# Six-layer model: attentions, state-space mixer, soft mixture of experts, quantised MLP

A Trainium2 kernel in raw Bass, and a series of changes to it. Each change is traced through the code, then its result is given.

The kernel keeps the residual `k.X` in SBUF and runs six layers over it, each with scoped buffers. Engines are ordered by hand: `Stage.by` attaches an increment to an issued instruction and returns a mark, `k.wait` makes an engine wait for marks, and `k.bank_free` holds the mark that frees each PSUM bank. In `mixer`, a convolution and a projection yield `delta`, B and C; `spread` broadcasts B and C rows into `Bb` and `Cb`. The 64 units (two halves, four channel tiles, eight state pairs) pass through `prepare`, `recur` and `total`: ScalarE and GpSimd build decays and inputs, VectorE scans and multiplies by C, and TensorE sums the states in bank 4 or 5. A generator, advanced by `fill_in`, interleaves the context projection of a later layer on banks 2, 3, 6 and 7.

## The inputs

The reference program's inputs, by name, type and shape:

~~~text
x: float32 [4, 256, 256]
ctx_1024: float32 [4, 4096, 256]
mask_BxSxS2_ik1: int32 [4, 256, 4096]
L0_xattn_Wq: float32 [1024, 256]
L0_xattn_bq: float32 [1024]
L0_xattn_Wk: float32 [1024, 256]
L0_xattn_bk: float32 [1024]
L0_xattn_Wv: float32 [1024, 256]
L0_xattn_bv: float32 [1024]
L0_xattn_Wo: float32 [256, 1024]
L0_xattn_bo: float32 [256]
L0_attn_in_w: float32 [1024, 256]
L0_attn_conv_w: float32 [512, 1, 4]
L0_attn_conv_b: float32 [512]
L0_attn_xproj_w: float32 [48, 512]
L0_attn_dt_w: float32 [512, 16]
L0_attn_dt_b: float32 [512]
L0_attn_A_log: float32 [512, 16]
L0_attn_D: float32 [512]
L0_attn_out_w: float32 [256, 512]
L0_ffn_norm_gamma: float32 [256]
L0_ffn_slot_norm_gamma: float32 [256]
L0_ffn_slot_embeds: float32 [8, 128, 256]
L0_ffn_w1: float32 [8, 256, 1024]
L0_ffn_b1: float32 [8, 1024]
L0_ffn_w2: float32 [8, 1024, 256]
L0_ffn_b2: float32 [8, 256]
L1_xattn_Wq: float32 [256, 256]
L1_xattn_bq: float32 [256]
L1_xattn_Wk: float32 [256, 256]
L1_xattn_bk: float32 [256]
L1_xattn_Wv: float32 [256, 256]
L1_xattn_bv: float32 [256]
L1_xattn_Wo: float32 [256, 256]
L1_xattn_bo: float32 [256]
L1_attn_Wq: float32 [256, 256]
L1_attn_bq: float32 [256]
L1_attn_Wk: float32 [256, 256]
L1_attn_bk: float32 [256]
L1_attn_Wv: float32 [256, 256]
L1_attn_bv: float32 [256]
L1_attn_Wo: float32 [256, 256]
L1_attn_bo: float32 [256]
L1_ffn_w_gate: float32 [768, 256]
L1_ffn_w_up: float32 [768, 256]
L1_ffn_w_down: float32 [256, 768]
~~~

## The kernel

This version passes the check below. Parts that the changes do not touch are left out, as marked.

~~~python
from contextlib import ExitStack
import concourse.bass as bass
from concourse import mybir
F32 = mybir.dt.float32
F32R = mybir.dt.float32r
BF16 = mybir.dt.bfloat16
I32 = mybir.dt.int32
ALU = mybir.AluOpType
ACT = mybir.ActivationFunctionType
AX = mybir.AxisListType
RED = bass.bass_isa.ReduceOp
P = 128
BANK = 512
B = 4
S = 256
D = 256
S2 = 4096
KD = D // P
QT = S // P
NT = B * QT
TOK = B * S
LN_EPS = 1e-5
XN_DH = 16
XN_HEADS = 4
XN_GROUPS = D // XN_DH // XN_HEADS
class Stage:
    def __init__(self, k, name):
        self.sem = k.ctx.enter_context(k.nc.semaphore(name))
        self.count = 0
    def by(self, instruction, step=1):
        instruction.then_inc(self.sem, step)
        self.count += step
        return (self, self.count)
class Kernel:
    def __init__(self, nc, ctx, dram, out):
        self.nc, self.ctx, self.dram, self.out = nc, ctx, dram, out
        self.seen = {}
        self.pe, self.act, self.dve, self.pool, self.sp = nc.tensor, nc.scalar, nc.vector, nc.gpsimd, nc.sync
        self.stages = {}
    def sb(self, name, shape, dt=F32, *, scope=None):
        return (scope or self.ctx).enter_context(self.nc.sbuf_tensor(name, shape, dt))
    def stage(self, name):
        if name not in self.stages:
            self.stages[name] = Stage(self, name)
        return self.stages[name]
    def load(self, name, dst, src, queue=None, after=()):
        queue = queue or self.sp
        self.wait(queue, *after)
        return self.stage(name).by(queue.dma_start(dst, src), 16)
    def wait(self, engine, *marks):
        for mark in marks:
            if mark is None:
                continue
            stage, value = mark
            if self.seen.get((id(engine), stage), 0) < value:
                engine.wait_ge(stage.sem, value)
                self.seen[(id(engine), stage)] = value
def setup(k):
    k.X = k.sb("x_residual", [P, NT, D])
    k.PS = k.ctx.enter_context(k.nc.psum_tensor("psum", [P, 8, BANK], F32))
# ... lines 61 to 70 left out
    cleared = consts.by(k.pool.memset(k.eps[:], LN_EPS))
    k.wait(k.pool, cleared)
    k.consts_ready = consts.by(k.pool.affine_select(
        out=k.ident[:], in_=k.ident[:], compare_op=ALU.not_equal, fill=1.0, base=0, pattern=[[-1, P]],
# ... lines 75 to 83 left out
def transposed(k, name, src, marks, dst, banks):
    done_pe, done = k.stage(f"{name}_pe"), []
    n = 0
    for g in range(NT // 4):
        both = []
        for c in range(KD):
            bank = banks[n % len(banks)]
            k.wait(k.pe, k.bank_free[bank])
            for j in range(4):
                k.wait(k.pe, marks[4 * g + j])
                last = k.pe.transpose(k.PS[:, bank, j * P:(j + 1) * P], src[:, 4 * g + j, c * P:(c + 1) * P],
                                      k.ident[:])
            there = done_pe.by(last)
            out = dst[:, c, 4 * g * P:4 * (g + 1) * P]
# ... lines 98 to 103 left out
            k.bank_free[bank] = mark
            both.append(mark)
            n += 1
        done.append(both)
    return done
def layer_norm(k, banks):
    ln = k.stage("ln_dve")
    for t in range(NT):
        k.wait(k.dve, k.x_ready[t])
        stats = ln.by(k.dve.bn_stats(k.stats[:, t, :], k.X[:, t, :]))
    k.wait(k.dve, stats)
    for t in range(NT):
        var = ln.by(k.dve.bn_aggr(k.mv[:, t, :], k.stats[:, t, :]))
    k.wait(k.act, var)
    root = k.stage("ln_act").by(k.act.activation(k.std[:], k.mv[:, :, 1], ACT.Sqrt, bias=k.eps[:, 0:1]))
    k.wait(k.dve, root)
    rstd = ln.by(k.dve.reciprocal(k.rstd[:], k.std[:]))
    k.wait(k.dve, rstd, var)
    k.y_ready = [ln.by(k.dve.tensor_scalar(k.Y[:, t, :], k.X[:, t, :], k.mv[:, t, 0:1], k.rstd[:, t:t + 1],
                                           ALU.subtract, ALU.mult)) for t in range(NT)]
    k.yt_ready = transposed(k, "yt", k.Y, k.y_ready, k.YT, banks)
def cross_attention_wide(k):
    DH, MASKED = 1024, -2.0 ** 15
    HK, CH = DH // P, S2 // BANK
    JC = BANK // P
    PIECES = 4
    scale = DH ** -0.5
    d = k.dram
    with ExitStack() as scope:
        def sb(name, shape, dt=F32):
            return k.sb("xw_" + name, shape, dt, scope=scope)
# ... lines 135 to 139 left out
        E = sb("scores", [P, 2, S2])
        wq, wk, wv, wo = (E[:, n // 2, n % 2 * HK * D:(n % 2 + 1) * HK * D].rearrange("p (k d) -> p k d", k=HK)
                          for n in range(4))
        ET = sb("weights_transposed", [P, 2, JC, P])
        A, M = sb("a", [P, KD, D]), sb("m", [P, KD, D])
        cq, u = sb("cq", [P, KD]), sb("u", [P, KD])
        small = sb("small", [P, 2, NT])
        fill = sb("fill", [P, NT])
        rowC = sb("row_constant", [P, D])
        qT = sb("q_folded", [P, KD, TOK])
        neg, total, rinv = sb("neg_max", [P, NT]), sb("sum", [P, NT]), sb("rsum", [P, NT])
        peaks, sums = sb("chunk_peaks", [P, 2, CH]), sb("piece_sums", [P, 2, PIECES])
# ... lines 152 to 154 left out
        for name, tile in (("L0_xattn_Wq", wq), ("L0_xattn_Wk", wk)):
            w_in.append(k.load("xw_" + name, tile, d[name].rearrange("(k p) d -> p k d", p=P)))
        for name, tile in (("L0_xattn_bq", bq), ("L0_xattn_bk", bk), ("L0_xattn_bv", bv)):
            w_in.append(k.load("xw_" + name, tile[:], d[name], k.act))
        bo_in = k.load("xw_bo", bo[:], d["L0_xattn_bo"].rearrange("(a d) -> a d", a=1).partition_broadcast(P), k.act)
        ct_in, cn_in, mask_in = {}, {}, {}
        def load_ctxT(b, c, after=()):
            ct_in[b, c] = k.load(f"xw_ctxT{c}", ctxT[:, c, :, :],
                                 d["ctxT"][b].rearrange("(k p) s -> p k s", p=P)[:, :, c * BANK:(c + 1) * BANK],
                                 after=after)
        def load_ctxN(b, c, after=()):
            cn_in[b, c] = k.load(f"xw_ctxN{c}", ctxN[:, c, :, :],
                                 d["ctx_1024"][b, c * BANK:(c + 1) * BANK, :].rearrange("(j p) d -> p j d", p=P),
                                 after=after)
        def load_mask(i, after=()):
            mask_in[i] = k.load(f"xw_mask{i % 2}", mask[:, i % 2, :],
                                d["mask_BxSxS2_ik1"][i // QT, (i % QT) * P:(i % QT + 1) * P, :], after=after)
# ... lines 172 to 185 left out
        def folded(bank, left, right, out, after):
            k.wait(k.pe, k.bank_free[bank], *after)
            for c in range(KD):
                for h in range(HK):
                    last = k.pe.matmul(k.PS[:, bank, c * D:(c + 1) * D], left[:, h, c * P:(c + 1) * P], right[:, h, :],
                                       start=(h == 0), stop=(h == HK - 1))
            there = pe.by(last)
            k.wait(k.dve, there)
            k.bank_free[bank] = prep.by(k.dve.tensor_copy(out[:], k.PS[:, bank, :].rearrange("p (c n) -> p c n", c=KD)))
            return k.bank_free[bank]
# ... lines 196 to 208 left out
        n = 0
        for half in range(TOK // BANK):
            for c in range(KD):
                bank = 6 + n % 2
# ... lines 213 to 226 left out
        k.wait(k.dve, pe.by(last), vec_done)
        c_done = k.bank_free[5] = prep.by(k.dve.tensor_scalar(small[:, 0, :], k.PS[:, 5, 0:NT], beta[:, 0:1], -scale,
                                                              ALU.add, ALU.mult))
        k.wait(k.dve, c_done)
        fill_done = prep.by(k.dve.tensor_scalar(fill[:], small[:, 0, :], MASKED, None, ALU.add))
        M_done = folded(4, wv, wo, M, (wv_in, wo_in))
        k.wait(k.pe, k.bank_free[5], wide)
        for h in range(HK):
            last = k.pe.matmul(k.PS[:, 5, 0:D], bvB[:, h, :], wo[:, h, :], start=(h == 0), stop=(h == HK - 1))
        k.wait(k.dve, pe.by(last), bo_in)
        row = k.bank_free[5] = prep.by(k.dve.tensor_tensor(rowC[:], k.PS[:, 5, 0:D], bo[:], ALU.add))
        k.wait(k.pool, row, k.y_ready[NT - 1])
        plus = k.stage("xw_plus_pool")
        x_plus = [plus.by(k.pool.tensor_tensor(k.X[:, t, :], k.X[:, t, :], rowC[:], ALU.add)) for t in range(NT)]
        s_pe, s_dve, s_act = k.stage("xw_scores_pe"), k.stage("xw_scores_dve"), k.stage("xw_fill_act")
        t_pe, e_act = k.stage("xw_transposed_pe"), k.stage("xw_exp_act")
        t_act, t_dve = k.stage("xw_et_act"), k.stage("xw_et_dve")
        z_pe, z_act, z_dve = k.stage("xw_z_pe"), k.stage("xw_z_act"), k.stage("xw_z_dve")
        E_free, exp_done, scores_read = [A_done, row], {}, {}
        peaks_done, peak_done, exp_piece = {}, {}, {}
        S_BANKS, T_BANKS, Z_BANK, ZT_BANK, O_BANK = (0, 1, 2), (3, 4), 5, 6, 7
        ET_free = [None, None]
        count = {"s": 0, "t": 0}
        def scores(i):
            b = i // QT
            k.wait(k.act, E_free[i % 2], fill_done)
            filled = s_act.by(k.act.activation(E[:, i % 2, :], k.zero[:, 0:1].to_broadcast([P, S2]), ACT.Identity,
                                               bias=fill[:, i:i + 1]))
            for c in range(CH):
# ... lines 256 to 261 left out
                there = s_pe.by(last)
                if i % QT == QT - 1 and b + 1 < B:
                    load_ctxT(b + 1, c, after=(there,))
                k.wait(k.dve, there, filled, mask_in[i])
# ... lines 266 to 272 left out
        def exponentials(i, piece):
            if piece == 0:
                k.wait(k.dve, peaks_done[i])
                peak_done[i] = s_dve.by(k.dve.tensor_reduce(neg[:, i:i + 1], peaks[:, i % 2, :], AX.X, ALU.max,
                                                            negate=True))
            k.wait(k.act, peak_done[i], scores_read.get(i - 2))
            part = E[:, i % 2, piece * S2 // PIECES:(piece + 1) * S2 // PIECES]
            exp_done[i] = exp_piece[i, piece] = e_act.by(k.act.activation(
                part, part, ACT.Exp, bias=neg[:, i:i + 1], accum_out=sums[:, i % 2, piece:piece + 1]))
        def reciprocal_sum(i):
            k.wait(k.dve, exp_done[i])
            k.wait(k.dve, s_dve.by(k.dve.tensor_reduce(total[:, i:i + 1], sums[:, i % 2, :], AX.X, ALU.add)))
            scores_read[i] = s_dve.by(k.dve.reciprocal(rinv[:, i:i + 1], total[:, i:i + 1]))
        def weighted(i):
            b = i // QT
            et_ready = {}
            def turn(c):
                bank, slot = T_BANKS[c % 2], c % 2
                k.wait(k.pe, k.bank_free[bank], exp_piece[i, c * PIECES // CH])
                for j in range(JC):
                    at = c * BANK + j * P
                    last = k.pe.transpose(k.PS[:, bank, j * P:(j + 1) * P], E[:, i % 2, at:at + P], k.ident[:])
                there = t_pe.by(last)
                if c == CH - 1:
# ... lines 297 to 303 left out
            for c in range(CH):
# ... lines 305 to 307 left out
                for j in range(JC):
                    last = k.pe.matmul(k.PS[:, Z_BANK, 0:D], ET[:, c % 2, j, :], ctxN[:, c, j, :],
                                       start=(c + j == 0), stop=(c == CH - 1 and j == JC - 1))
                there = ET_free[c % 2] = z_pe.by(last)
                if i % QT == QT - 1 and b + 1 < B:
                    load_ctxN(b + 1, c, after=(there,))
                if i + 1 < NT and c >= CH - 2 - PIECES and c < CH - 2:
                    exponentials(i + 1, c - (CH - 2 - PIECES))
                if c == 1:
# ... lines 317 to 320 left out
            for c in range(KD):
                last = k.pe.transpose(k.PS[:, ZT_BANK, c * P:(c + 1) * P], z[:, c * P:(c + 1) * P], k.ident[:])
            z_free[0] = z_pe.by(last)
            k.wait(k.dve, z_free[0], zt_free[0])
# ... lines 325 to 331 left out
            k.x_ready[i] = k.bank_free[O_BANK] = z_dve.by(
                k.dve.tensor_tensor(k.X[:, i, :], k.X[:, i, :], k.PS[:, O_BANK, 0:D], ALU.add))
        z_free, zt_free = [None], [None]
        for i in range(NT):
# ... lines 336 to 343 left out
def mixer(k):
    DI, N, RANK, TAPS = 512, 16, 16, 4
    DT, PAD = DI // P, TAPS - 1
    HALF = 2 * S
    NQ = 2
    NU = N // NQ
    DECAYS, STATES = 3, 5
    AHEAD, BEHIND = 2, 2
    d = k.dram
    with ExitStack() as scope:
        def sb(name, shape, dt=F32):
            return k.sb("mx_" + name, shape, dt, scope=scope)
        out_w = sb("out_w", [P, DT, D])
        conv_w, conv_b = sb("conv_w", [P, DT, TAPS]), sb("conv_b", [P, DT])
        dt_w, dt_b = sb("dt_w", [P, DI]), sb("dt_b", [P, DT])
        A, skip = sb("a", [P, DT, N]), sb("skip", [P, DT])
        Bb, Cb = sb("b_all_channels", [P, N, HALF]), sb("c_all_channels", [P, N, HALF])
        in_w = Bb[:].rearrange("p n t -> p (n t)")[:, 0:2 * KD * DI].rearrange("p (k n) -> p k n", k=KD)
        xproj = Bb[:, N - 1, :].rearrange("p (k n) -> p k n", k=DT)
        xpad = Cb[:].rearrange("p n t -> p (n t)")[:, 0:2 * B * (PAD + S)].rearrange("p (a b s) -> p a b s", a=2, b=B)
        U = sb("u", [P, DT, TOK])
        gate = [k.Y[:].rearrange("p t d -> p (t d)")[:, i * TOK:(i + 1) * TOK] for i in range(2)]
        gate += [k.YT[:, 0, :], k.YT[:, 1, :]]
        delta = sb("delta", [P, DT, TOK])
        du = sb("du", [P, 2, HALF])
        xdbl = sb("dt_b_c", [P, TOK])
        decay, state = sb("decay", [P, DECAYS, NQ, HALF]), sb("state", [P, STATES, NQ, HALF])
        clear = k.stage("mx_clear")
        clear.by(k.pool.memset(xproj, 0.0))
        clear.by(k.pool.memset(dt_w[:], 0.0))
        cleared = clear.by(k.pool.memset(xpad[:, :, :, 0:PAD], 0.0))
        in_ready = k.load("mx_in_w", in_w, d["L0_attn_in_wT"].rearrange("(k p) n -> p k n", p=P))
        small = []
        for name, tile in (("conv_w", conv_w), ("conv_b", conv_b), ("dt_b", dt_b), ("D", skip), ("A_log", A)):
            small.append(k.load("mx_" + name, tile[:], d["L0_attn_" + name], k.act))
        small.append(k.load("mx_xproj", xproj[:, :, 0:RANK + 2 * N], d["L0_attn_xproj_wT"].rearrange(
            "(k p) n -> p k n", p=P), after=(cleared,)))
        small.append(k.load("mx_dt_w", dt_w[0:RANK, :], d["L0_attn_dt_wT"]))
        out_ready = k.load("mx_out_w", out_w[:], d["L0_attn_out_wT"].rearrange("(k p) n -> p k n", p=P))
        layer_norm(k, [0, 1, 2, 3])
        pe, act, dve, pool = (k.stage("mx_" + n) for n in ("pe", "act", "dve", "pool"))
        turn = [0]
        def bank():
            turn[0] += 1
            return (0, 1, 4, 5)[turn[0] % 4]
        context = context_projection(k, sb, (2, 3, 6, 7))
        def fill_in(pieces):
            for _ in range(pieces):
                next(context, None)
        xpad_free = [None, None]
        u_ready, gate_ready = [], []
        yt = [m for half in k.yt_ready for m in half]
        for m in range(2 * DT):
            slot = m % 2
            copied, held = [], []
            for half in range(2):
                b = bank()
                held.append(b)
                k.wait(k.pe, in_ready, k.bank_free[b], *yt)
                for kd in range(KD):
# ... lines 404 to 406 left out
                if m < DT:
                    k.wait(k.act, there, cleared, xpad_free[slot])
                    k.bank_free[b] = act.by(k.act.copy(xpad[:, slot, 2 * half:2 * half + 2, PAD:],
                                                       k.PS[:, b, :].rearrange("p (b s) -> p b s", b=2)))
                    copied.append(k.bank_free[b])
            if m == 2 * DT - 2:
                late = held
# ... lines 414 to 416 left out
                gates = [(m, half, held[half]) for half in range(2)]
            if m == 2 * DT - 1:
                gates = [(m - 1, half, late[half]) for half in range(2)] + gates
            for mm, half, b in gates:
                k.wait(k.act, there)
                k.bank_free[b] = act.by(k.act.activation(gate[mm - DT][:, half * BANK:(half + 1) * BANK],
                                                         k.PS[:, b, :], ACT.Silu))
                gate_ready.append(k.bank_free[b])
            if m < DT:
                u = U[:, m, :].rearrange("p (b s) -> p b s", b=B)
                k.wait(k.dve, *copied, *small)
                tap = dve.by(k.dve.tensor_scalar(u, xpad[:, slot, :, 0:S], conv_w[:, m, 0:1], conv_b[:, m:m + 1],
                                                 ALU.mult, ALU.add))
                for j in range(1, TAPS):
                    k.wait(k.dve, tap)
                    tap = dve.by(k.dve.scalar_tensor_tensor(u, xpad[:, slot, :, j:j + S], conv_w[:, m, j:j + 1], u,
                                                            ALU.mult, ALU.add))
                xpad_free[slot] = tap
                k.wait(k.act, tap)
                u_ready.append(act.by(k.act.activation(U[:, m, :], U[:, m, :], ACT.Silu)))
                fill_in(2)
        fill_in(4)
        for half in range(2):
            b = bank()
            k.wait(k.pe, k.bank_free[b], *u_ready, *small)
            for m in range(DT):
                last = k.pe.matmul(k.PS[:, b, :], xproj[:, m, :], U[:, m, half * BANK:(half + 1) * BANK],
                                   start=(m == 0), stop=(m == DT - 1))
            k.wait(k.dve, pe.by(last))
            xdbl_ready = k.bank_free[b] = dve.by(k.dve.tensor_copy(xdbl[:, half * BANK:(half + 1) * BANK],
                                                                   k.PS[:, b, :]))
        k.wait(k.act, *small)
        k.wait(k.dve, act.by(k.act.activation(A[:], A[:], ACT.Exp)))
        A_ready = dve.by(k.dve.tensor_scalar(A[:], A[:], -1.0, None, ALU.mult))
        delta_ready = []
        for m in range(DT):
            lo = 4 * (m % 2)
            fill_in(2)
            e, w, lw = (Cb[:, N - 2 * (3 * (m % 2) + i + 1):N - 2 * (3 * (m % 2) + i), :].rearrange("p a t -> p (a t)")
                        for i in range(3))
            x = k.PS[:, lo:lo + 2, :].rearrange("p a t -> p (a t)")
            k.wait(k.pe, k.bank_free[lo], k.bank_free[lo + 1], xdbl_ready)
            for half in range(2):
                last = k.pe.matmul(k.PS[:, lo + half, :], dt_w[:, m * P:(m + 1) * P],
                                   xdbl[:, half * BANK:(half + 1) * BANK], start=True, stop=True)
            there = pe.by(last)
            k.wait(k.act, there, *delta_ready[m - 2:m - 1])
            size = act.by(k.act.activation(e, x, ACT.Abs, bias=dt_b[:, m:m + 1]))
            k.wait(k.act, size)
            e_done = act.by(k.act.activation(e, e, ACT.Exp, scale=-1.0))
            k.wait(k.dve, there, size)
            relu = dve.by(k.dve.tensor_scalar(delta[:, m, :], x, dt_b[:, m:m + 1], 0.0, ALU.add, ALU.max))
            k.bank_free[lo] = k.bank_free[lo + 1] = relu
            k.wait(k.dve, e_done)
            w_done = dve.by(k.dve.tensor_scalar(w, e, 1.0, None, ALU.add))
            k.wait(k.act, w_done)
            ln_done = act.by(k.act.activation(lw, w, ACT.Ln))
            k.wait(k.dve, ln_done, w_done)
            rest = dve.by(k.dve.scalar_tensor_tensor(w, w, 1.0, e, ALU.subtract, ALU.subtract))
            k.wait(k.dve, rest, relu)
            full = dve.by(k.dve.tensor_tensor(lw, lw, w, ALU.subtract))
            k.wait(k.dve, full)
            delta_ready.append(dve.by(k.dve.tensor_tensor(delta[:, m, :], delta[:, m, :], lw, ALU.add)))
        spread_pe, spread_act = k.stage("mx_spread_pe"), k.stage("mx_spread_act")
        decay_act, decay_pool = k.stage("mx_decay_act"), k.stage("mx_decay_pool")
        in_pool, scan_dve, out_dve = k.stage("mx_in_pool"), k.stage("mx_scan_dve"), k.stage("mx_out_dve")
        sum_pe, gated = k.stage("mx_sum_pe"), k.stage("mx_gated_dve")
        spread_ready, in_used, out_used = {}, {}, {}
        def spread(half, q):
            for n in range(q * NQ, (q + 1) * NQ):
                for row, dst, used in ((RANK + n, Bb, in_used.get(q)), (RANK + N + n, Cb, out_used.get(q))):
                    b = turn[0] % 2
                    turn[0] += 1
                    k.wait(k.pe, k.bank_free[b], xdbl_ready)
                    there = spread_pe.by(k.pe.matmul(k.PS[:, b, :], k.ident[:, row:row + 1].to_broadcast([P, P]),
                                                     xdbl[:, half * HALF:(half + 1) * HALF], start=True, stop=True))
                    k.wait(k.act, there, used, *delta_ready)
                    spread_ready[half, q] = k.bank_free[b] = spread_act.by(k.act.copy(dst[:, n, :], k.PS[:, b, :]))
        units = [(half, m, q) for half in range(2) for m in range(DT) for q in range(NU)]
        decay_free, state_free, du_ready, decay_ready = [None] * DECAYS, [None] * STATES, {}, {}
        in_done, C_ready, G_ready = {}, {}, {}
        def prepare(i):
            half, m, q = units[i]
            tokens = slice(half * HALF, (half + 1) * HALF)
            if q == 0:
                k.wait(k.pool, delta_ready[m], *u_ready, in_done.get(i - NU - 1))
                du_ready[half, m] = in_pool.by(k.pool.tensor_tensor(du[:, m % 2, :], delta[:, m, tokens],
                                                                    U[:, m, tokens], ALU.mult))
            k.wait(k.act, A_ready, delta_ready[m], delta_ready[-1], decay_free[i % DECAYS])
            for j in range(NQ):
                exped = decay_act.by(k.act.activation(decay[:, i % DECAYS, j, :], delta[:, m, tokens], ACT.Exp,
                                                      scale=A[:, m, q * NQ + j:q * NQ + j + 1]))
            k.wait(k.pool, exped)
            starts = decay[:, i % DECAYS, :, :].rearrange("p n (b s) -> p n b s", b=2)[:, :, :, 0]
            decay_ready[i] = decay_pool.by(k.pool.memset(starts, 0.0))
            k.wait(k.pool, du_ready[half, m], spread_ready[half, q], state_free[i % STATES])
            in_done[i] = in_used[q] = in_pool.by(k.pool.tensor_tensor(
                state[:, i % STATES, :, :], du[:, m % 2, None, :].to_broadcast([P, NQ, HALF]),
                Bb[:, q * NQ:(q + 1) * NQ, :], ALU.mult))
        def recur(i):
            half, m, q = units[i]
            h = state[:, i % STATES, :, :]
            flat = h.rearrange("p n t -> p (n t)")
            k.wait(k.dve, in_done[i], decay_ready[i])
            scanned = scan_dve.by(k.dve.tensor_tensor_scan(flat, decay[:, i % DECAYS, :, :].rearrange("p n t -> p (n t)"),
                                                           flat, 0.0, ALU.mult, ALU.add))
            decay_free[i % DECAYS] = scanned
            k.wait(k.dve, scanned, spread_ready[half, q])
            out = out_used[q] = out_dve.by(k.dve.tensor_tensor(h, h, Cb[:, q * NQ:(q + 1) * NQ, :], ALU.mult))
            C_ready[i] = out
        def total(i):
            half, m, q = units[i]
            out = C_ready[i]
            acc = 4 + (i // NU) % 2
            k.wait(k.pe, out, k.bank_free[acc])
            for j in range(NQ):
                last = k.pe.matmul(k.PS[:, acc, :], k.ident[:], state[:, i % STATES, j, :], start=(q + j == 0),
                                   stop=(q == NU - 1 and j == NQ - 1))
            summed = state_free[i % STATES] = sum_pe.by(last)
            if q == NU - 1:
                tokens = slice(half * HALF, (half + 1) * HALF)
                k.wait(k.dve, summed, du_ready[half, m], *gate_ready)
                y = gated.by(k.dve.scalar_tensor_tensor(U[:, m, tokens], U[:, m, tokens], skip[:, m:m + 1],
                                                        k.PS[:, acc, :], ALU.mult, ALU.add))
                k.bank_free[acc] = y
                k.wait(k.dve, y)
                G_ready[half, m] = gated.by(k.dve.tensor_tensor(U[:, m, tokens], U[:, m, tokens], gate[m][:, tokens],
                                                                ALU.mult))
        for q in range(NU):
            spread(0, q)
        for i in range(-AHEAD, len(units) + BEHIND):
            new = i + AHEAD
            if 0 <= new < len(units):
                if units[new][0] == 1 and units[new][1] == 0:
                    spread(1, units[new][2])
                prepare(new)
            if 0 <= i < len(units):
                fill_in(1)
                recur(i)
                fill_in(1)
            if 0 <= i - BEHIND:
                total(i - BEHIND)
        fill_in(len(units) * 4)
        done = k.stage("mx_out_pe")
        for t in range(NT):
            b = 6 + t % 2
            k.wait(k.pe, out_ready, k.bank_free[b], *(G_ready[t * P // HALF, m] for m in range(DT)))
            for m in range(DT):
                last = k.pe.matmul(k.PS[:, b, 0:D], U[:, m, t * P:(t + 1) * P], out_w[:, m, :], start=(m == 0),
                                   stop=(m == DT - 1))
            k.wait(k.dve, done.by(last))
            k.x_ready[t] = k.bank_free[b] = k.stage("mx_x_dve").by(
                k.dve.tensor_tensor(k.X[:, t, :], k.X[:, t, :], k.PS[:, b, 0:D], ALU.add))
    k.nc.all_engine_barrier()
def soft_moe(k):
    E, HID = 8, 1024
    HM = HID // P
    SLOTS = E * P
    NORM_MIN = 1e-12
    scale = float(D) ** 0.5
    d = k.dram
    with ExitStack() as scope:
        def sb(name, shape, dt=F32):
            return k.sb("moe_" + name, shape, dt, scope=scope)
# ... lines 581 to 585 left out
        b1, b2 = sb("b1", [P, E, HM]), sb("b2", [P, E, D])
        mix, mixT = sb("mix", [P, 2, SLOTS]), sb("mix_transposed", [P, E, TOK])
        mix_neg, mix_sum, mix_r = sb("mix_neg_max", [P, NT]), sb("mix_sum", [P, NT]), sb("mix_rsum", [P, NT])
        fill = sb("fill", [P, 2, TOK])
        fill_neg, fill_sum, fill_r = (sb(n, [P, E, B]) for n in ("fill_neg_max", "fill_sum", "fill_rsum"))
        fillT = sb("fill_transposed", [P, NT, P])
        slot_in = sb("slot_inputs", [P, 2, KD, B * P])
        H = sb("hidden", [P, HM, B * P])
        EO = sb("expert_out", [P, E, B, D])
# ... lines 595 to 601 left out
        def load_expert(e, h_done=None, eo_done=None):
            w1_in[e] = k.load(f"moe_w1_{e % 2}", w1[:, e % 2, :, :],
                              d["L0_ffn_w1"][e].rearrange("(k p) h -> p k h", p=P), after=(h_done,))
            w2_in[e] = k.load(f"moe_w2_{e % 2}", w2[:, e % 2, :, :],
                              d["L0_ffn_w2"][e].rearrange("(k p) n -> p k n", p=P), after=(eo_done,))
# ... lines 607 to 631 left out
        TURN, GO = (4, 5), (6, 7)
        turns, gos, hs = [0], [0], [0]
        def logits(stationary, moving, tile):
            k.wait(k.pe, k.bank_free[0], k.bank_free[1], *ready)
            for half in range(2):
                for kd in range(KD):
                    last = k.pe.matmul(k.PS[:, half, :], stationary[:, kd, tile * P:(tile + 1) * P],
                                       moving[:, kd, half * BANK:(half + 1) * BANK], start=(kd == 0), stop=(kd == KD - 1))
            return pe.by(last), k.PS[:, 0:2, :].rearrange("p a n -> p (a n)")
        def turned(sources, dst, after, dst_free, engine):
# ... lines 642 to 644 left out
            for j, src in enumerate(sources):
                last = k.pe.transpose(k.PS[:, bank, j * P:(j + 1) * P], src, k.ident[:])
            there = pe.by(last)
            k.wait(engine, there, *dst_free)
# ... lines 649 to 656 left out
        def mix_weights(t):
            there, L = logits(k.YT, slotsT, t)
            k.wait(k.dve, there)
            peak = dve.by(k.dve.tensor_reduce(mix_neg[:, t:t + 1], L, AX.X, ALU.max, negate=True))
            k.wait(k.act, peak, mix_free[t % 2])
            exped = act.by(k.act.activation(mix[:, t % 2, :], L, ACT.Exp, bias=mix_neg[:, t:t + 1],
                                            accum_out=mix_sum[:, t:t + 1]))
            k.bank_free[0] = k.bank_free[1] = mixed[t] = exped
            k.wait(k.dve, exped)
            mix_r_ready[t] = dve.by(k.dve.reciprocal(mix_r[:, t:t + 1], mix_sum[:, t:t + 1]))
        mix_r_ready = {}
        def mix_turned(t):
            for g in range(E // 4):
                there, mark = turned([mix[:, t % 2, e * P:(e + 1) * P] for e in range(4 * g, 4 * g + 4)],
                                     mixT[:, 4 * g:4 * g + 4, t * P:(t + 1) * P], (mixed[t],), (), k.dve)
                mixT_ready.append(mark)
            mix_free[t % 2] = there
        fill_free, filled, slot_ready = [None, None], {}, {}
        fillT_free, slot_in_free = [None], [None, None]
        fillT_ready = {}
        def fill_weights(e):
            there, L = logits(slotsT, k.YT, e)
            k.wait(k.dve, there)
            peak = dve.by(k.dve.tensor_reduce(fill_neg[:, e, :], L.rearrange("p (b s) -> p b s", b=B), AX.X, ALU.max,
                                              negate=True))
            k.wait(k.act, peak, fill_free[e % 2])
            for b in range(B):
# ... lines 684 to 691 left out
        def fill_turned(e):
            marks = []
            for g in range(NT // 4):
                there, mark = turned([fill[:, e % 2, t * P:(t + 1) * P] for t in range(4 * g, 4 * g + 4)],
                                     fillT[:, 4 * g:4 * g + 4, :], (filled[e],), (fillT_free[0],), k.dve)
                marks.append(mark)
            fill_free[e % 2] = there
            fillT_ready[e] = marks
# ... lines 700 to 729 left out
        def outputs(e, batches):
            for b in batches:
# ... lines 732 to 740 left out
                EO_ready[e, b] = k.bank_free[bank] = dve.by(k.dve.tensor_tensor(EO[:, e, b, :], k.PS[:, bank, 0:D],
                                                                                b2[:, e, :], ALU.add))
            H_free[0] = there
            return there
# ... lines 745 to 761 left out
        for t in range(NT):
# ... lines 763 to 769 left out
            k.x_ready[t] = k.bank_free[bank] = k.stage("moe_x").by(k.dve.scalar_tensor_tensor(
                k.X[:, t, :], k.PS[:, bank, 0:D], mix_r[:, t:t + 1], k.X[:, t, :], ALU.mult, ALU.add))
    k.nc.all_engine_barrier()
def context_scratch(k):
    dram = k.nc.dram_tensor
    k.K_parts = dram("k_parts", (B, 3, D, S2), BF16, kind="Internal").ap()
    k.V_all = dram("v_all", (B, XN_GROUPS, P, S2 // P, XN_HEADS * XN_DH), F32, kind="Internal").ap()
    k.context_stored = {}
def split_words(k, hi_mark_stage, lo_mark_stage, x, hi, lo, hi_engine, lo_engine, after, free=()):
    k.wait(hi_engine, *after, *free)
    hi_done = hi_mark_stage.by(hi_engine.copy(hi, x) if hi_engine is k.act else hi_engine.tensor_copy(hi, x))
    k.wait(lo_engine, hi_done, *after, *free)
    return hi_done, lo_mark_stage.by(lo_engine.tensor_tensor(lo, x, hi.bitcast(F32), ALU.subtract))
def products(k, out, left, right, **group):
    terms = [(l[i], r[j]) for l, r in zip(left, right) for i, j in ((0, 0), (0, 1), (1, 0))]
    for n, (l, r) in enumerate(terms):
        last = k.pe.matmul(out, l, r, start=(n == 0), stop=(n == len(terms) - 1), **group)
    return last
def context_projection(k, sb, banks):
    CH, JC = S2 // BANK, BANK // P
# ... lines 790 to 796 left out
    V = sb("ctx_v", [P, XN_GROUPS, JC, XN_HEADS * XN_DH])
# ... lines 798 to 800 left out
    pe, act, dve, pool = (k.stage("ctx_" + n) for n in ("pe", "act", "dve", "pool"))
    minus_ready = act.by(k.act.mul(minus[:], k.ident[:], -1.0))
    words = [minus_ready]
    for w, w2 in ((wk, wk2), (wv, wv2)):
# ... lines 805 to 808 left out
    def fetch(i):
        if i >= len(chunks):
            return
        b, c = chunks[i]
        chunk_in[i] = k.load("ctx_chunk", ctxT[:], d["ctxT"][b].rearrange("(k p) s -> p k s", p=P)
                             [:, :, c * BANK:(c + 1) * BANK], after=chunk_free[0])
    def divide(i):
        split[i] = split_words(k, act, pool, ctxT[:], ctx2[:, i % 2, 0, :, :], ctx2[:, i % 2, 1, :, :], k.act, k.pool,
                               (chunk_in[i],), (words_free[i % 2],))
        chunk_free[0] = split[i]
    pending = []
    def advance():
        for steps in list(pending):
            steps.pop(0)()
            if not steps:
                pending.remove(steps)
    def k_piece(i, m, bank):
# ... lines 826 to 830 left out
        def rounded(n, there):
            k.wait(k.act, there, parts_free[slot] if n == 0 else None)
            return act.by(k.act.activation(parts[:, slot, n, :], x, ACT.Identity, bias=bk[:, m:m + 1]))
        state = [rounded(0, there)]
        def next_part(n):
            k.wait(k.pe, state[0])
            left = pe.by(k.pe.matmul(x, minus[:], parts[:, slot, n - 1, :], start=False, stop=True,
                                     skip_group_check=True))
            state[0] = rounded(n, left)
            if n == 2:
                k.bank_free[bank] = state[0]
                parts_free[slot] = k.context_stored["k", b, m, c] = k.load(
                    f"ctx_k_store{slot}", k.K_parts[b, :, m * P:(m + 1) * P, c * BANK:(c + 1) * BANK].rearrange(
                        "a p s -> p a s"), parts[:, slot, :, :], after=(state[0],))
# ... lines 845 to 880 left out
def cross_attention_narrow(k):
    G, HG, DH = XN_GROUPS, XN_HEADS, XN_DH
    W = 32
    KT = S2 // P
    STEPS = KT // 2
    PART_ROWS = 6 * DH
    ROWS = PART_ROWS + 3
    Q_PART, K_PART = (0, 1, 2, 0, 1, 0), (0, 0, 0, 1, 1, 2)
    HALVES = 2
    CH = S2 // BANK
    scale = DH ** -0.5
    d = k.dram
    Qd = k.nc.dram_tensor("q_parts", (3, D, TOK), BF16, kind="Internal").ap()
# ... lines 894 to 898 left out
    with ExitStack() as scope:
        def sb(name, shape, dt=F32):
            return k.sb("xn_" + name, shape, dt, scope=scope)
# ... lines 902 to 904 left out
        Q, K = sb("q_stack", [P, G * HG, TOK], BF16), sb("k_stack", [P, 2, HG, S2], BF16)
# ... lines 906 to 913 left out
        O, OT = sb("o", [P, QT, D]), sb("o_transposed", [P, KD, S])
# ... lines 915 to 928 left out
        def load_keys(n, half, after=()):
            b, g = groups[n]
            cols = slice(half * S2 // HALVES, (half + 1) * S2 // HALVES)
            stored = [k.context_stored["k", b, g * HG * DH // P, c] for c in range(CH)]
            for t in range(6):
                src = k.K_parts[b, K_PART[t], g * HG * DH:(g + 1) * HG * DH, cols].rearrange("(h i) s -> i h s", h=HG)
                K_in[n, half] = k.load(f"xn_keys{n % 2}{half}", K[t * DH:(t + 1) * DH, n % 2, :, cols], src,
                                       after=(*after, *stored))
        def load_values(n):
            b, g = groups[n]
            stored = [k.context_stored["v", b, c] for c in range(CH)]
            V_in[n] = k.load("xn_values", Vin[:], k.V_all[b, g], after=(Vin_free[0], *stored))
            k.wait(k.pool, V_in[n], V_free[n % 2], consts)
            V_ready[n] = Vin_free[0] = k.stage("xn_v_pool").by(k.pool.tensor_copy(
                V[:, n % 2, :, :, 0:DH], Vin[:].rearrange("p t (h n) -> p t h n", h=HG)))
# ... lines 944 to 976 left out
        MAX_BANKS, EXP_BANKS, ACC, MISC = (0, 1, 2), (3, 4, 5), 6, 7
# ... lines 978 to 1049 left out
        O_free, OT_free, sums_free = [None], [None], [None]
        def normalised(n, summed):
            b, g = groups[n]
            V_free[n % 2] = summed
            k.wait(k.act, summed, sums_free[0])
            copied = k.bank_free[ACC] = out_act.by(k.act.copy(sums[:], k.PS[:, ACC, 0:S]))
            k.wait(k.pe, copied, k.bank_free[MISC])
# ... lines 1057 to 1060 left out
            turned = k.PS[:, MISC, 0:QT * P].rearrange("p (q h w) -> p q h w", q=QT, h=HG)
            k.wait(k.dve, out_dve.by(k.dve.reciprocal(rsum[:], turned[:, :, :, DH])))
            for q in range(QT):
                mark = k.bank_free[MISC] = out_dve.by(k.dve.tensor_tensor(
# ... lines 1065 to 1101 left out
        N = len(groups)
# ... lines 1103 to 1124 left out
def causal_attention(k):
    d = k.dram
    scale = D ** -0.5
    HIDDEN = -3.0e38
    with ExitStack() as scope:
        def sb(name, shape, dt=F32):
            return k.sb("ca_" + name, shape, dt, scope=scope)
# ... lines 1132 to 1135 left out
        A, AT = sb("weights", [P, NT, S]), sb("weights_transposed", [P, NT, S])
        neg, total, rsum = sb("neg_max", [P, NT]), sb("sum", [P, NT]), sb("rsum", [P, NT])
        O, OT = sb("o", [P, NT, D]), sb("o_transposed", [P, KD, TOK])
# ... lines 1139 to 1151 left out
        def bank():
            turn[0] += 1
            return turn[0] % 8
# ... lines 1155 to 1224 left out
def quantised_mlp(k):
    I, BLOCK = 768, 32
    IT = I // P
    ROUND = 1.5 * 2.0 ** 23
    W_MAX, A_MAX, U_STEPS, SCALE_MIN = 7.0, 32767.0, 65536.0, 1e-12
    d = k.dram
    with ExitStack() as scope:
        def sb(name, shape, dt=F32):
            return k.sb("ml_" + name, shape, dt, scope=scope)
        w_up, w_gate, w_down = sb("w_up", [P, IT, D]), sb("w_gate", [P, IT, D]), sb("w_down", [P, KD, I])
        upT, gateT, downT = sb("up_t", [P, KD, I]), sb("gate_t", [P, KD, I]), sb("down_t", [P, IT, D])
        NB = IT * D // BLOCK
# ... lines 1237 to 1249 left out
        for n, (w, _) in enumerate(ws):
# ... lines 1251 to 1253 left out
            k.wait(k.dve, w_in[n])
            k.wait(k.dve, wd.by(k.dve.tensor_reduce(s, blocks, AX.X, ALU.max, apply_absolute_value=True)))
            k.wait(k.dve, wd.by(k.dve.tensor_scalar(s, s, 1.0 / W_MAX, SCALE_MIN, ALU.mult, ALU.max)))
            k.wait(k.pool, wd.by(k.dve.reciprocal(r, s)), w_in[n])
            spread = (P, NB, BLOCK)
            k.wait(k.pool, wp.by(k.pool.tensor_tensor(blocks, blocks, r[:, :, None].to_broadcast(spread), ALU.mult)))
            k.wait(k.pool, wp.by(k.pool.tensor_scalar(flat, flat, ROUND, None, ALU.add)))
            k.wait(k.pool, wp.by(k.pool.tensor_scalar(flat, flat, ROUND, W_MAX, ALU.subtract, ALU.min)))
            k.wait(k.pool, wp.by(k.pool.tensor_scalar(flat, flat, -W_MAX - 1.0, None, ALU.max)))
            w_ready.append(wp.by(k.pool.tensor_tensor(blocks, blocks, s[:, :, None].to_broadcast(spread), ALU.mult)))
# ... lines 1264 to 1266 left out
        def bank():
            turn[0] += 1
            return turn[0] % 6
        def turned(w, n, rows, cols, dst):
            marks = []
            for c in range(cols):
# ... lines 1273 to 1301 left out
        def quantise(v, n, ready):
            k.wait(k.act, ready, round_ready)
            mark = act.by(k.act.activation(v, v, ACT.Identity, bias=round_col[:, 0:1], scale=scales[:, n, 1:2]))
            k.wait(k.dve, mark)
            mark = dve.by(k.dve.tensor_scalar(v, v, ROUND, A_MAX, ALU.subtract, ALU.min))
            k.wait(k.dve, mark)
            return dve.by(k.dve.tensor_scalar(v, v, -A_MAX - 1.0, scales[:, n, 0:1], ALU.max, ALU.mult))
# ... lines 1309 to 1370 left out
def store(k):
    done = k.load("x_stored", k.out.rearrange("b (q p) d -> p (b q) d", p=P), k.X[:], after=k.x_ready)
    k.wait(k.sp, done)
LAYERS = [cross_attention_wide, mixer, soft_moe, cross_attention_narrow, causal_attention,
          quantised_mlp]
def program(nc, dram, out, upto=6):
    with ExitStack() as ctx:
        k = Kernel(nc, ctx, dram, out)
        setup(k)
        context_scratch(k)
        for layer in LAYERS[:upto]:
            layer(k)
        store(k)
# ... lines 1384 to 1402 left out
def kernel(**inputs):
# ... lines 1404 to 1407 left out
    dram = {name: nc.dram_tensor("in_" + name, a.shape, mybir.dt.from_np(a.dtype), kind="ExternalInput").ap()
            for name, a in arrays.items()}
    out = nc.dram_tensor("out_x", (B, S, D), F32, kind="ExternalOutput").ap()
# ... lines 1411 to 1414 left out
~~~

## The check

Each version is built for the chip and then run in the instruction-level simulator with its race detector on. The run must end, and the outputs must be finite and agree with the reference within bounds. A version can fail by a data race (a PSUM bank conflict among them), a semaphore race, a deadlock, NaN or inf, wrong values, a read of memory that it has not written, or a refusal by the build. The simulator fills memory that was never written with NaN and refuses most reads of bytes that still belong to an earlier tile.

## Change 1, to the kernel above

~~~diff
--- before.py
+++ after.py
@@ -360,14 +360,17 @@
         Bb, Cb = sb("b_all_channels", [P, N, HALF]), sb("c_all_channels", [P, N, HALF])
         in_w = Bb[:].rearrange("p n t -> p (n t)")[:, 0:2 * KD * DI].rearrange("p (k n) -> p k n", k=KD)
         xproj = Bb[:, N - 1, :].rearrange("p (k n) -> p k n", k=DT)
+        COPY = P // 2
         xpad = Cb[:].rearrange("p n t -> p (n t)")[:, 0:2 * B * (PAD + S)].rearrange("p (a b s) -> p a b s", a=2, b=B)
         U = sb("u", [P, DT, TOK])
         gate = [k.Y[:].rearrange("p t d -> p (t d)")[:, i * TOK:(i + 1) * TOK] for i in range(2)]
         gate += [k.YT[:, 0, :], k.YT[:, 1, :]]
         delta = sb("delta", [P, DT, TOK])
         du = sb("du", [P, 2, HALF])
-        xdbl = sb("dt_b_c", [P, TOK])
+        xwords = sb("dt_b_c_words", [P, TOK], F32R)
+        pick = sb("selector", [P, COPY], F32R)
         decay, state = sb("decay", [P, DECAYS, NQ, HALF]), sb("state", [P, STATES, NQ, HALF])
+        xdbl = decay[:, 0, :, :].rearrange("p n t -> p (n t)")
         clear = k.stage("mx_clear")
         clear.by(k.pool.memset(xproj, 0.0))
         clear.by(k.pool.memset(dt_w[:], 0.0))
@@ -376,8 +379,10 @@
         small = []
         for name, tile in (("conv_w", conv_w), ("conv_b", conv_b), ("dt_b", dt_b), ("D", skip), ("A_log", A)):
             small.append(k.load("mx_" + name, tile[:], d["L0_attn_" + name], k.act))
-        small.append(k.load("mx_xproj", xproj[:, :, 0:RANK + 2 * N], d["L0_attn_xproj_wT"].rearrange(
-            "(k p) n -> p k n", p=P), after=(cleared,)))
+        for at in (0, COPY):
+            both_copies = k.load("mx_xproj", xproj[:, :, at:at + RANK + 2 * N], d["L0_attn_xproj_wT"].rearrange(
+                "(k p) n -> p k n", p=P), after=(cleared,))
+        small.append(both_copies)
         small.append(k.load("mx_dt_w", dt_w[0:RANK, :], d["L0_attn_dt_wT"]))
         out_ready = k.load("mx_out_w", out_w[:], d["L0_attn_out_wT"].rearrange("(k p) n -> p k n", p=P))
         layer_norm(k, [0, 1, 2, 3])
@@ -432,10 +437,10 @@
                     tap = dve.by(k.dve.scalar_tensor_tensor(u, xpad[:, slot, :, j:j + S], conv_w[:, m, j:j + 1], u,
                                                             ALU.mult, ALU.add))
                 xpad_free[slot] = tap
+                fill_in(2)
                 k.wait(k.act, tap)
                 u_ready.append(act.by(k.act.activation(U[:, m, :], U[:, m, :], ACT.Silu)))
-                fill_in(2)
-        fill_in(4)
+        fill_in(2)
         for half in range(2):
             b = bank()
             k.wait(k.pe, k.bank_free[b], *u_ready, *small)
@@ -443,15 +448,18 @@
                 last = k.pe.matmul(k.PS[:, b, :], xproj[:, m, :], U[:, m, half * BANK:(half + 1) * BANK],
                                    start=(m == 0), stop=(m == DT - 1))
             k.wait(k.dve, pe.by(last))
-            xdbl_ready = k.bank_free[b] = dve.by(k.dve.tensor_copy(xdbl[:, half * BANK:(half + 1) * BANK],
-                                                                   k.PS[:, b, :]))
+            cols = slice(half * BANK, (half + 1) * BANK)
+            xdbl_ready = dve.by(k.dve.tensor_copy(xdbl[:, cols], k.PS[:, b, :]))
+            k.wait(k.dve, dve.by(k.dve.tensor_copy(xwords[:, cols], k.PS[:, b, :])))
+            words_ready = k.bank_free[b] = dve.by(k.dve.tensor_tensor(
+                xwords[COPY:, cols], k.PS[COPY:, b, :], xwords[COPY:, cols].bitcast(F32), ALU.subtract))
+        pick_ready = dve.by(k.dve.tensor_tensor(pick[:], k.ident[:, 0:COPY], k.ident[:, COPY:], ALU.add))
         k.wait(k.act, *small)
         k.wait(k.dve, act.by(k.act.activation(A[:], A[:], ACT.Exp)))
         A_ready = dve.by(k.dve.tensor_scalar(A[:], A[:], -1.0, None, ALU.mult))
         delta_ready = []
         for m in range(DT):
             lo = 4 * (m % 2)
-            fill_in(2)
             e, w, lw = (Cb[:, N - 2 * (3 * (m % 2) + i + 1):N - 2 * (3 * (m % 2) + i), :].rearrange("p a t -> p (a t)")
                         for i in range(3))
             x = k.PS[:, lo:lo + 2, :].rearrange("p a t -> p (a t)")
@@ -469,6 +477,7 @@
             k.bank_free[lo] = k.bank_free[lo + 1] = relu
             k.wait(k.dve, e_done)
             w_done = dve.by(k.dve.tensor_scalar(w, e, 1.0, None, ALU.add))
+            fill_in(2)
             k.wait(k.act, w_done)
             ln_done = act.by(k.act.activation(lw, w, ACT.Ln))
             k.wait(k.dve, ln_done, w_done)
@@ -487,9 +496,9 @@
                 for row, dst, used in ((RANK + n, Bb, in_used.get(q)), (RANK + N + n, Cb, out_used.get(q))):
                     b = turn[0] % 2
                     turn[0] += 1
-                    k.wait(k.pe, k.bank_free[b], xdbl_ready)
-                    there = spread_pe.by(k.pe.matmul(k.PS[:, b, :], k.ident[:, row:row + 1].to_broadcast([P, P]),
-                                                     xdbl[:, half * HALF:(half + 1) * HALF], start=True, stop=True))
+                    k.wait(k.pe, k.bank_free[b], words_ready, pick_ready)
+                    there = spread_pe.by(k.pe.matmul(k.PS[:, b, :], pick[:, row:row + 1].to_broadcast([P, P]),
+                                                     xwords[:, half * HALF:(half + 1) * HALF], start=True, stop=True))
                     k.wait(k.act, there, used, *delta_ready)
                     spread_ready[half, q] = k.bank_free[b] = spread_act.by(k.act.copy(dst[:, n, :], k.PS[:, b, :]))
         units = [(half, m, q) for half in range(2) for m in range(DT) for q in range(NU)]
@@ -523,16 +532,15 @@
             decay_free[i % DECAYS] = scanned
             k.wait(k.dve, scanned, spread_ready[half, q])
             out = out_used[q] = out_dve.by(k.dve.tensor_tensor(h, h, Cb[:, q * NQ:(q + 1) * NQ, :], ALU.mult))
-            C_ready[i] = out
+            k.wait(k.dve, out)
+            C_ready[i] = out_dve.by(k.dve.tensor_tensor(h[:, 0, :], h[:, 0, :], h[:, 1, :], ALU.add))
         def total(i):
             half, m, q = units[i]
             out = C_ready[i]
             acc = 4 + (i // NU) % 2
             k.wait(k.pe, out, k.bank_free[acc])
-            for j in range(NQ):
-                last = k.pe.matmul(k.PS[:, acc, :], k.ident[:], state[:, i % STATES, j, :], start=(q + j == 0),
-                                   stop=(q == NU - 1 and j == NQ - 1))
-            summed = state_free[i % STATES] = sum_pe.by(last)
+            summed = state_free[i % STATES] = sum_pe.by(k.pe.matmul(
+                k.PS[:, acc, :], k.ident[:], state[:, i % STATES, 0, :], start=(q == 0), stop=(q == NU - 1)))
             if q == NU - 1:
                 tokens = slice(half * HALF, (half + 1) * HALF)
                 k.wait(k.dve, summed, du_ready[half, m], *gate_ready)
~~~

The change stores the B/C projection as two-word F32R rows in `xwords` spread through `pick`, lays `xdbl` over `decay` slot 0, adds state pairs on the vector engine before one matmul, and moves `fill_in` calls. Two things are to be checked: whether every read of `xdbl` ends before `decay` slot 0 is written, and whether `xwords[COPY:]` holds the remainders that `pick` adds back.

`xdbl` is now `decay[:, 0, :, :]`, two planes of 512 columns. Its readers are the eight matmuls of the `delta` loop; `spread` reads `xwords` instead. The slot's next writer is `prepare(0)`, whose exponentials wait for `delta_ready[-1]`. For m = 3 that mark leads back through `ln_done`, `w_done`, `e_done` and `size` to the matmul mark `there`. The Trainium skill's page "TensorE: Matmul & The Clock Gate" states that matmuls complete in program order, so all eight reads are over before the write.

The loads fill `xproj` columns 0 to 47 and 64 to 111, and the memset leaves zeros elsewhere, so bank rows r and r + 64 hold the same sum. `tensor_copy` rounds both into `xwords`; after the wait on it, the subtraction leaves the remainder in `xwords[COPY:, cols]`. Column `row` of `pick` has ones at `row` and `row + 64`, with `row` at most 47, so the matmul adds word and remainder.

In `total` the one matmul reads plane 0, which already holds both planes once `C_ready[i]` is met.

Verdict: it passes the check.

Result: the version passed the check.

## Change 2, on top of change 1

~~~diff
--- before.py
+++ after.py
@@ -380,9 +380,8 @@
         for name, tile in (("conv_w", conv_w), ("conv_b", conv_b), ("dt_b", dt_b), ("D", skip), ("A_log", A)):
             small.append(k.load("mx_" + name, tile[:], d["L0_attn_" + name], k.act))
         for at in (0, COPY):
-            both_copies = k.load("mx_xproj", xproj[:, :, at:at + RANK + 2 * N], d["L0_attn_xproj_wT"].rearrange(
-                "(k p) n -> p k n", p=P), after=(cleared,))
-        small.append(both_copies)
+            small.append(k.load("mx_xproj", xproj[:, :, at:at + RANK + 2 * N], d["L0_attn_xproj_wT"].rearrange(
+                "(k p) n -> p k n", p=P), after=(cleared,)))
         small.append(k.load("mx_dt_w", dt_w[0:RANK, :], d["L0_attn_dt_wT"]))
         out_ready = k.load("mx_out_w", out_w[:], d["L0_attn_out_wT"].rearrange("(k p) n -> p k n", p=P))
         layer_norm(k, [0, 1, 2, 3])
@@ -550,13 +549,11 @@
                 k.wait(k.dve, y)
                 G_ready[half, m] = gated.by(k.dve.tensor_tensor(U[:, m, tokens], U[:, m, tokens], gate[m][:, tokens],
                                                                 ALU.mult))
-        for q in range(NU):
-            spread(0, q)
         for i in range(-AHEAD, len(units) + BEHIND):
             new = i + AHEAD
             if 0 <= new < len(units):
-                if units[new][0] == 1 and units[new][1] == 0:
-                    spread(1, units[new][2])
+                if units[new][1] == 0:
+                    spread(units[new][0], units[new][2])
                 prepare(new)
             if 0 <= i < len(units):
                 fill_in(1)
~~~

The change appends a mark to `small` for each of the two `xproj` loads, and issues every `spread` inside the unit loop just before the first `prepare` that needs it. Two things are to be checked: whether each wait on the `mx_xproj` semaphore identifies finished loads while both may be in flight, and whether `spread_ready[half, q]` is set before `prepare` and `recur` use it.

Both `xproj` loads use the stage `mx_xproj` on the SP queue, so their marks are 16 and 32, and `small` now holds both. The second load waits only for `cleared`, which SP has already waited for, so nothing holds it back until the first has landed. At m = 0, `k.wait(k.dve, *copied, *small)` therefore issues a VectorE wait for 16 and then one for 32. The Trainium skill's page "DMA: Bandwidth & Descriptors" says that a load's increments arrive engine by engine, and that two loads in flight on one semaphore can fill the count together. The value 16 can thus be reached by either load or by parts of both, and the wait does not identify the first.

`spread(units[new][0], units[new][2])` runs when `units[new][1] == 0`, directly before `prepare(new)`; later channel tiles find the entry set, and `recur` follows two iterations later. That place holds.

On a chip the wait for 32 follows before the tap and needs both loads complete, so no data suffers. The ambiguous wait for 16 is itself a semaphore race.

Verdict: it fails with a semaphore race.

Result: the version failed with a semaphore race.

~~~text
SemaphoreRace: DVE (I-2062) waits for semaphore $154 mx_xproj >= 16, which can be met by SP (I-1964) (incremented it to 16) and also by SP (I-1965) (incremented it to 32): on hardware the wait may pass after either.
~~~

## Change 3, on top of change 1

~~~diff
--- before.py
+++ after.py
@@ -550,13 +550,11 @@
                 k.wait(k.dve, y)
                 G_ready[half, m] = gated.by(k.dve.tensor_tensor(U[:, m, tokens], U[:, m, tokens], gate[m][:, tokens],
                                                                 ALU.mult))
-        for q in range(NU):
-            spread(0, q)
         for i in range(-AHEAD, len(units) + BEHIND):
             new = i + AHEAD
             if 0 <= new < len(units):
-                if units[new][0] == 1 and units[new][1] == 0:
-                    spread(1, units[new][2])
+                if units[new][1] == 0:
+                    spread(units[new][0], units[new][2])
                 prepare(new)
             if 0 <= i < len(units):
                 fill_in(1)
~~~

The change drops the up-front loop of `spread(0, q)` and calls `spread` for both halves inside the unit loop, before the first `prepare` of each `q`. Two things are to be checked: whether `spread_ready[half, q]` covers all `Bb` and `Cb` rows that `prepare` and `recur` read, and whether `in_used` and `out_used` hold the last readers when the second half overwrites those rows.

`spread(half, q)` copies rows 2q and 2q + 1 of `Bb` and `Cb`, four ScalarE copies, and `spread_ready[half, q]` ends as the fourth copy's mark. The Trainium skill's page "PSUM — Partial Sum Buffer" states that ScalarE's queue is strict FIFO, so this mark covers all four. `prepare` and `recur` read `q * NQ:(q + 1) * NQ`, the same two rows. Units 0 to 7 and 32 to 39 have m = 0 and call `spread` directly before their own `prepare`; the other channel tiles reuse the entry.

In the second half, `spread(1, q)` is issued at i = 30 + q. The last first-half reader of the `Bb` rows is `prepare(24 + q)`, issued at i = 22 + q, and of the `Cb` rows `recur(24 + q)`, at i = 24 + q. Both have set `in_used[q]` and `out_used[q]`, and the copies wait on them as `used`. In the first half `used` is None, and `*delta_ready` covers the earlier contents.

A late `spread(0, q)` now follows exponentials into `decay` slot 0, but it reads `xwords`, a separate tile, so `xdbl` may be gone.

Verdict: it passes the check.

Result: the version passed the check.

## Change 4, on top of change 1

~~~diff
--- before.py
+++ after.py
@@ -437,10 +437,10 @@
                     tap = dve.by(k.dve.scalar_tensor_tensor(u, xpad[:, slot, :, j:j + S], conv_w[:, m, j:j + 1], u,
                                                             ALU.mult, ALU.add))
                 xpad_free[slot] = tap
-                fill_in(2)
                 k.wait(k.act, tap)
                 u_ready.append(act.by(k.act.activation(U[:, m, :], U[:, m, :], ACT.Silu)))
-        fill_in(2)
+                fill_in(2)
+        fill_in(4)
         for half in range(2):
             b = bank()
             k.wait(k.pe, k.bank_free[b], *u_ready, *small)
@@ -532,15 +532,16 @@
             decay_free[i % DECAYS] = scanned
             k.wait(k.dve, scanned, spread_ready[half, q])
             out = out_used[q] = out_dve.by(k.dve.tensor_tensor(h, h, Cb[:, q * NQ:(q + 1) * NQ, :], ALU.mult))
-            k.wait(k.dve, out)
-            C_ready[i] = out_dve.by(k.dve.tensor_tensor(h[:, 0, :], h[:, 0, :], h[:, 1, :], ALU.add))
+            C_ready[i] = out
         def total(i):
             half, m, q = units[i]
             out = C_ready[i]
             acc = 4 + (i // NU) % 2
             k.wait(k.pe, out, k.bank_free[acc])
-            summed = state_free[i % STATES] = sum_pe.by(k.pe.matmul(
-                k.PS[:, acc, :], k.ident[:], state[:, i % STATES, 0, :], start=(q == 0), stop=(q == NU - 1)))
+            for j in range(NQ):
+                last = k.pe.matmul(k.PS[:, acc, :], k.ident[:], state[:, i % STATES, j, :], start=(q + j == 0),
+                                   stop=(q == NU - 1 and j == NQ - 1))
+            summed = state_free[i % STATES] = sum_pe.by(last)
             if q == NU - 1:
                 tokens = slice(half * HALF, (half + 1) * HALF)
                 k.wait(k.dve, summed, du_ready[half, m], *gate_ready)
~~~

The change returns `total` to one identity matmul per state plane, removes the vector add of the planes, and puts the `fill_in` calls of the convolution part back after the Silu. Two things are to be checked: whether the `start` and `stop` flags over `q` and `j` sum each plane once, and whether the moved context pieces respect `k.bank_free` and the waits around them.

`C_ready[i]` is `out`, the mark of the multiply over both planes of `h`, and `total` makes TensorE wait for it. The eight units of one half and channel tile share `i // NU`, hence one bank, 4 or 5. `start` is true only at q = 0, j = 0, and `stop` only at q = 7, j = 1, so 8 × 2 = 16 matmuls form one group and each plane enters once. The next group in that bank waits for `k.bank_free[acc]`, set to `y`. `state_free` takes the mark of j = 1, after both plane reads.

In the convolution loop the two pieces move past `k.wait(k.act, tap)` and one Silu on `U[:, m, :]`, which touches no PSUM bank. `fill_in(4)` brings two further pieces ahead of the projection, whose `bank()` gives 0, 1, 4 or 5, while the context holds 2, 3, 6 and 7. The generator keeps its own sequence. Every mark comes from `Stage.by` after its instruction is issued, so every wait points backward and no circle can form. The calls total 8 + 4 + 8 + 128 + 256 = 404, two more than in the version it starts from.

Verdict: it passes the check.

Result: the version passed the check.

## Change 5, to the kernel above

~~~diff
--- before.py
+++ after.py
@@ -360,6 +360,7 @@
         Bb, Cb = sb("b_all_channels", [P, N, HALF]), sb("c_all_channels", [P, N, HALF])
         in_w = Bb[:].rearrange("p n t -> p (n t)")[:, 0:2 * KD * DI].rearrange("p (k n) -> p k n", k=KD)
         xproj = Bb[:, N - 1, :].rearrange("p (k n) -> p k n", k=DT)
+        COPY = P // 2
         xpad = Cb[:].rearrange("p n t -> p (n t)")[:, 0:2 * B * (PAD + S)].rearrange("p (a b s) -> p a b s", a=2, b=B)
         U = sb("u", [P, DT, TOK])
         gate = [k.Y[:].rearrange("p t d -> p (t d)")[:, i * TOK:(i + 1) * TOK] for i in range(2)]
@@ -469,6 +470,7 @@
             k.bank_free[lo] = k.bank_free[lo + 1] = relu
             k.wait(k.dve, e_done)
             w_done = dve.by(k.dve.tensor_scalar(w, e, 1.0, None, ALU.add))
+            fill_in(2)
             k.wait(k.act, w_done)
             ln_done = act.by(k.act.activation(lw, w, ACT.Ln))
             k.wait(k.dve, ln_done, w_done)
@@ -523,16 +525,15 @@
             decay_free[i % DECAYS] = scanned
             k.wait(k.dve, scanned, spread_ready[half, q])
             out = out_used[q] = out_dve.by(k.dve.tensor_tensor(h, h, Cb[:, q * NQ:(q + 1) * NQ, :], ALU.mult))
-            C_ready[i] = out
+            k.wait(k.dve, out)
+            C_ready[i] = out_dve.by(k.dve.tensor_tensor(h[:, 0, :], h[:, 0, :], h[:, 1, :], ALU.add))
         def total(i):
             half, m, q = units[i]
             out = C_ready[i]
             acc = 4 + (i // NU) % 2
             k.wait(k.pe, out, k.bank_free[acc])
-            for j in range(NQ):
-                last = k.pe.matmul(k.PS[:, acc, :], k.ident[:], state[:, i % STATES, j, :], start=(q + j == 0),
-                                   stop=(q == NU - 1 and j == NQ - 1))
-            summed = state_free[i % STATES] = sum_pe.by(last)
+            summed = state_free[i % STATES] = sum_pe.by(k.pe.matmul(
+                k.PS[:, acc, :], k.ident[:], state[:, i % STATES, 0, :], start=(q == 0), stop=(q == NU - 1)))
             if q == NU - 1:
                 tokens = slice(half * HALF, (half + 1) * HALF)
                 k.wait(k.dve, summed, du_ready[half, m], *gate_ready)
@@ -542,18 +543,16 @@
                 k.wait(k.dve, y)
                 G_ready[half, m] = gated.by(k.dve.tensor_tensor(U[:, m, tokens], U[:, m, tokens], gate[m][:, tokens],
                                                                 ALU.mult))
-        for q in range(NU):
-            spread(0, q)
         for i in range(-AHEAD, len(units) + BEHIND):
             new = i + AHEAD
+            fill_in(1)
             if 0 <= new < len(units):
-                if units[new][0] == 1 and units[new][1] == 0:
-                    spread(1, units[new][2])
+                if units[new][1] == 0:
+                    spread(units[new][0], units[new][2])
                 prepare(new)
             if 0 <= i < len(units):
-                fill_in(1)
                 recur(i)
-                fill_in(1)
+            fill_in(1)
             if 0 <= i - BEHIND:
                 total(i - BEHIND)
         fill_in(len(units) * 4)
~~~

The change sums state planes on the vector engine before a single matmul, issues `spread` inside the unit loop, adds and moves `fill_in` calls, and defines an unused `COPY`. Two things are to be checked: whether `total` reads only the summed plane, with `state_free` covering all uses of the slot, and whether each `spread` precedes its readers in `prepare` and `recur`.

`recur` multiplies both planes of `h` by `Cb`, waits for `out`, and adds plane 1 into `h[:, 0, :]`; `C_ready[i]` marks the add. `total` waits for it and issues one matmul on `state[:, i % STATES, 0, :]`, with `start` at q = 0 and `stop` at q = 7, so eight pair sums enter the bank once each. Plane 1's last reader is the add, which the matmul follows, so the matmul's mark in `state_free` covers both planes. With five slots, `prepare(n)` waits for `total(n - 5)`, issued one iteration before it.

`spread` runs directly before `prepare(new)` for units 0 to 7 and 32 to 39, where m = 0, and `recur` of the same unit comes two iterations later. It reads `xdbl`, a tile of its own that the unit loop never writes. `spread(1, q)` is issued at i = 30 + q, after `prepare(24 + q)` and `recur(24 + q)` have set `in_used[q]` and `out_used[q]`.

The `fill_in` calls rise from 404 to 8 + 4 + 16 + 136 + 256 = 420, so the context pieces still run out.

Verdict: it passes the check.

Result: the version passed the check.
